# A change to a kernel

A Trainium2 kernel in raw Bass. Each change is traced through the code before it is run; then its result is given, and at the end why.

## The inputs

From the reference program:

~~~python
kernel_name = 'mk_flamingo_gated_d1_seqx_r8_60bf08'
~~~

The reference program's inputs, by name, type and shape:

~~~text
x: float32 [8, 128, 512]
ctx_4096: float32 [8, 128, 512]
g_xattn: float32 [1]
g_ffn: float32 [1]
L0_xattn_Wq: float32 [4096, 512]
L0_xattn_Wk: float32 [1024, 512]
L0_xattn_Wv: float32 [1024, 512]
L0_xattn_Wd: float32 [512, 4096]
L0_ffn_gate_q: int32 [1792, 512]
L0_ffn_gate_absmax: float32 [14336]
L0_ffn_up_q: int32 [1792, 512]
L0_ffn_up_absmax: float32 [14336]
L0_ffn_down_q: int32 [512, 1792]
L0_ffn_down_absmax: float32 [14336]
~~~

## The kernel

This version passes the check below. Parts that the changes do not touch are left out, as marked.

~~~python
from contextlib import ExitStack
import concourse.bass as bass
from concourse import mybir
ALU = mybir.AluOpType
ACT = mybir.ActivationFunctionType
F32 = mybir.dt.float32
F32R = mybir.dt.float32r
I32 = mybir.dt.int32
AX_X = mybir.AxisListType.X
P = 128
B, S, D = 8, 128, 512
TOK = B * S
HALF = TOK // 2
KT = D // P
NG, NE = 8, 4
M = 1792
MT = M // P
# ... lines 18 to 39 stand in the diff
    (12, 13): (0.12190712988376617, -0.16882582008838654),
# ... lines 41 to 44 left out
    (6, 7): (0.09105003625154495, 0.0),
# ... lines 46 to 53 stand in the diff
def flamingo(nc, x, ctx_t, gates, w_groups, ff_q, ff_absmax, out):
    ff_w = nc.dram_tensor("ff_dequantised", (P, FF), F32, kind="Internal").ap()
    with ExitStack() as stack:
        def sb(name, shape, dt=F32, on=None):
            return (on or stack).enter_context(nc.sbuf_tensor(name, shape, dt))
        def sem(name):
            return stack.enter_context(nc.semaphore(name))
        banks = [stack.enter_context(nc.psum_tensor(f"bank{i}", [P, D], F32)) for i in range(8)]
        proj_ps, s_ps, t_ps, o_ps, y_ps = banks[0:2], banks[2:4], banks[4], banks[5], banks[6:8]
        g_ps, u_ps = (banks[2:4], banks[6:8]), (banks[4:6], banks[0:2])
        xs = sb("xs", [P, B, D])
        ln_hi = sb("ln_hi", [P, KT, TOK], F32R)
        ln_lo = sb("ln_lo", [P, KT, TOK], F32R)
        xn = [sb(f"xn{i}", [P, D]) for i in range(2)]
        ident = sb("ident", [P, P])
# ... lines 69 to 77 left out
        attn = ExitStack()
        ctx_hi = sb("ctx_hi", [P, KT, TOK], F32R, attn)
        ctx_lo = sb("ctx_lo", [P, KT, TOK], F32R, attn)
        w_raw = [sb(f"w_raw{i}", [P, PIECE], F32, attn) for i in range(2)]
        w_hi = sb("w_hi", [P, W_G], F32R, attn)
        w_lo = sb("w_lo", [P, W_G], F32R, attn)
        k_hi = sb("k_hi", [P, TOK], F32R, attn)
# ... lines 85 to 92 stand in the diff
        rinv = [sb(f"rinv{i}", [P, NE], F32, attn) for i in range(2)]
# ... lines 94 to 107 stand in the diff
        gu_hi = [sb(f"gu_hi{i}", [P, 2, KT, P], F32R, ffs) for i in range(2)]
        gu_lo = [sb(f"gu_lo{i}", [P, 2, KT, P], F32R, ffs) for i in range(2)]
        silu = [sb(f"silu{i}", [P, HALF], F32, ffs) for i in range(2)]
        dn_raw = [sb(f"dn_raw{i}", [P, D], F32, ffs) for i in range(2)]
        h = sb("h", [P, MT, TOK], F32, ffs)
        dn_hi = [sb(f"dn_hi{i}", [P, D], F32R, ffs) for i in range(2)]
        dn_lo = [sb(f"dn_lo{i}", [P, D], F32R, ffs) for i in range(2)]
# ... lines 115 to 121 stand in the diff
        dn_in = [sem(f"dn_in{i}") for i in range(2)]
        out_done = sem("out_done")
        ident_zero, ident_done, mask_zero, mask_done = sem("ident_zero"), sem("ident_done"), sem("mask_zero"), sem("mask_done")
        half_set, line_at_set, gate_done = sem("half_set"), sem("line_at_set"), sem("gate_done")
        stats_done, mv_done, eps_done, rstd_done = sem("stats_done"), sem("mv_done"), sem("eps_done"), sem("rstd_done")
        xn_done, ln_turned, ln_hi_done, ln_split = sem("xn_done"), sem("ln_turned"), sem("ln_hi_done"), sem("ln_split")
        ctx_hi_done, ctx_split = sem("ctx_hi_done"), sem("ctx_split")
        w_hi_done, w_split = sem("w_hi_done"), sem("w_split")
        proj_done, proj_hi, proj_split = sem("proj_done"), sem("proj_hi"), sem("proj_split")
        s_done, s_masked, max_done, bias_done = sem("s_done"), sem("s_masked"), sem("max_done"), sem("bias_done")
        exp_done, rinv_done, norm_done = sem("exp_done"), sem("rinv_done"), sem("norm_done")
        t_done, pt_hi_done, pt_split = sem("t_done"), sem("pt_hi_done"), sem("pt_split")
        o_done, ot_hi_done, ot_split = sem("o_done"), sem("ot_hi_done"), sem("ot_split")
        y_done, y_added = sem("y_done"), sem("y_added")
        qc_done, act_lines, pool_lines = sem("qc_done"), sem("act_lines"), sem("pool_lines")
        env_step, env_done, w_scaled = sem("env_step"), sem("env_done"), sem("w_scaled")
# ... lines 138 to 140 left out
        down_done, fin_ready, fin_done = sem("down_done"), sem("fin_ready"), sem("fin_done")
        def f32(ap):
            return ap.bitcast(F32)
        def flat(tile):
            return tile[:, :, :].rearrange("p a b -> p (a b)")
        def flat4(tile):
            return tile[:, :, :, :].rearrange("p a k m -> p (a k m)")
# ... lines 148 to 179 stand in the diff
            else:
                dve.wait_ge(x_in[b], 16)
            nc.vector.bn_stats(stats[:, b, :], xs[:, b, :]).then_inc(stats_done, 1)
            dve.wait_ge(stats_done, done + b + 1)
            nc.vector.bn_aggr(mv[:, b, :], stats[:, b, :]).then_inc(mv_done, 1)
            dve.wait_ge(mv_done, done + b + 1)
            nc.vector.tensor_scalar(eps_var[:, b:b + 1], mv[:, b, 1:2], EPS, None, ALU.add).then_inc(eps_done, 1)
        def ln_power(pool, done, b):
            pool.wait_ge(eps_done, done + b + 1)
            nc.gpsimd.tensor_tensor(rstd[:, b:b + 1], eps_var[:, b:b + 1], minus_half[:, b:b + 1], ALU.pow).then_inc(rstd_done, 1)
        def ln_norm(dve, done, b):
            dve.wait_ge(rstd_done, done + b + 1)
            wait_past(dve, ln_turned, done + b - 1)
            nc.vector.tensor_scalar(xn[b % 2][:, :], xs[:, b, :], mv[:, b, 0:1], rstd[:, b:b + 1],
                                    ALU.subtract, ALU.mult).then_inc(xn_done, 1)
        def ln_turn(pe, done, b):
# ... lines 196 to 219 stand in the diff
            def load_absmax(c):
                for i in range(2):
                    sp.dma_start(absmax[64 * i:64 * (i + 1), :],
                                 ff_absmax[i, bass.ds(c * CH, CH)].partition_broadcast(64)).then_inc(absmax_in, 16)
            def store(c):
                sp.wait_ge(w_scaled, c + 1)
                sp.dma_start(ff_w[:, bass.ds(c * CH, CH)], w_out[:, :]).then_inc(w_stored, 16)
# ... lines 227 to 230 left out
            with sp.Fori(0, CHUNKS - 3) as c:
# ... lines 232 to 243 stand in the diff
                sp.dma_start(gu_raw[i][:, :], ff_w[:, bass.ds(j * FF_J, 2 * D)]).then_inc(gu_in[i], 16)
            def load_dn(j, i, free):
# ... lines 246 to 254 stand in the diff
            with sp.Fori(1, MT // 2) as jj:
                for i in range(2):
                    load_dn(jj * 2 + i, i, True)
            for b in range(B):
                sp.wait_ge(fin_done, b + 1)
                sp.dma_start(out[b], xs[:, b, :]).then_inc(out_done, 16)
            sp.wait_ge(out_done, 16 * B)
        @block.gpsimd
# ... lines 263 to 269 stand in the diff
                nc.gpsimd.tensor_tensor(lo, raw, f32(piece(p, w_raw, w_hi)[1]), ALU.subtract).then_inc(w_split, 1)
            def next_w(g, p, last):
# ... lines 272 to 278 stand in the diff
                                        ALU.mult).then_inc(norm_done, 1)
            def scale(c, i, ahead):
                pool.wait_ge(qc_done, c + (1 + ahead))
                pool.wait_ge(absmax_in, (c + 1) * 32)
                wait_past(pool, w_stored, c * 16)
# ... lines 284 to 315 stand in the diff
            pool.wait_ge(ident_zero, 1)
            nc.gpsimd.affine_select(out=ident[:, :], in_=ident[:, :], compare_op=ALU.not_equal, fill=1.0, base=0,
                                    pattern=[[-1, P]], channel_multiplier=1).then_inc(ident_done, 1)
            pool.wait_ge(mask_zero, 1)
# ... lines 320 to 344 stand in the diff
            with pool.Fori(0, MT // 2) as jj:
                for i in range(2):
# ... lines 347 to 375 stand in the diff
                for key in ACT_LINES:
                    fn = ACT.Relu if key == (8, 9) else ACT.Identity
# ... lines 378 to 414 stand in the diff
                for b in range(B):
                    slot(g, b, False)
            def high_gu(j, i, pair):
                act.wait_ge(gu_in[i], (pair + 1) * 16)
# ... lines 419 to 427 stand in the diff
                    wait_past(act, h_done, 2 * j + (t - 1))
                    nc.scalar.activation(silu[t][:, :], g_ps[i][t][:, :], ACT.Silu).then_inc(silu_done, 1)
            def down_parts(jj, i):
# ... lines 431 to 433 left out
                nc.scalar.activation(dn_hi[i][:, :], dn_raw[i][:, :], ACT.Copy).then_inc(dn_hi_done, 1)
# ... lines 435 to 447 left out
            with act.Fori(1, MT // 2) as jj:
                for i in range(2):
# ... lines 450 to 458 stand in the diff
                nc.vector.tensor_tensor(prob[i][:, :, :], s_ps[i][:, :].rearrange("p (e k) -> p e k", e=NE),
                                        mask[:, :].unsqueeze(1).to_broadcast([P, NE, P]), ALU.add).then_inc(s_masked, 1)
# ... lines 461 to 463 left out
                nc.vector.tensor_scalar(bias[i][:, :], bias[i][:, :], -SCALE, None, ALU.mult).then_inc(bias_done, 1)
# ... lines 465 to 476 stand in the diff
                                               ALU.mult, ALU.add).then_inc(y_added, 1)
# ... lines 478 to 489 stand in the diff
                nc.vector.tensor_tensor(low[:, :], low[:, :], line[i][4, 5][:, :], ALU.min).then_inc(env_step, 1)
                dve.wait_ge(env_step, c * 6 + 3)
                nc.vector.tensor_tensor(up[:, :], up[:, :], line[i][12, 13][:, :], ALU.max).then_inc(env_step, 1)
                dve.wait_ge(env_step, c * 6 + 4)
                nc.vector.scalar_tensor_tensor(low[:, :], q_c[i][:, :], LINE[6, 7][0], low[:, :],
# ... lines 495 to 550 stand in the diff
                slot(0, b, False)
# ... lines 552 to 558 stand in the diff
                for i in range(2):
# ... lines 560 to 575 left out
        def _(pe):
            def product(dst, terms):
                for i, (a_hi, a_lo, b_hi, b_lo) in enumerate(terms):
                    nc.tensor.matmul(dst, a_hi, b_lo, start=(i == 0), stop=False)
# ... lines 580 to 608 stand in the diff
                wait_past(pe, pt_split, n)
                for e in range(NE):
                    mm = nc.tensor.transpose(t_ps[:, e * P:(e + 1) * P], prob[i][:, e, :], ident[:, :])
                mm.then_inc(t_done, 1)
# ... lines 613 to 656 stand in the diff
                for b in range(B):
                    slot(g, b, False)
            for b in range(B + Y_LAG):
                slot(NG - 1, b, True)
            def hidden_tile(i, a, t):
                cols = slice(t * HALF, (t + 1) * HALF)
                product((g_ps, u_ps)[a][i][t][:, :], [(gu_hi[i][:, a, k, :], gu_lo[i][:, a, k, :], ln_hi[:, k, cols], ln_lo[:, k, cols])
                                                      for k in range(KT)]).then_inc((g_done, u_done)[a], 1)
# ... lines 665 to 670 left out
# ... lines 671 to 679 stand in the diff
# ... lines 680 to 685 left out
            def down(jj, first, last):
                for i in range(2):
# ... lines 688 to 690 left out
                    for b in range(B):
# ... lines 692 to 694 left out
                        mm = nc.tensor.matmul(banks[b][:, :], h_hi[i][:, toks], dn_hi[i][:, :], start=False, stop=(last and i == 1))
# ... lines 696 to 703 left out
_INS = ['x', 'ctx_4096', 'g_xattn', 'g_ffn', 'L0_xattn_Wq', 'L0_xattn_Wk', 'L0_xattn_Wv', 'L0_xattn_Wd',
        'L0_ffn_gate_q', 'L0_ffn_gate_absmax', 'L0_ffn_up_q', 'L0_ffn_up_absmax', 'L0_ffn_down_q', 'L0_ffn_down_absmax']
def lay_out(x, ctx_4096, g_xattn, g_ffn, L0_xattn_Wq, L0_xattn_Wk, L0_xattn_Wv, L0_xattn_Wd,
# ... lines 707 to 713 stand in the diff
    gu_absmax = [a.reshape(MT, P, KT, 2).transpose(3, 0, 2, 1).reshape(2, MT, D) for a in (L0_ffn_gate_absmax, L0_ffn_up_absmax)]
    down_absmax = L0_ffn_down_absmax.reshape(D, MT, 2).transpose(2, 1, 0)
# ... lines 716 to 734 left out
~~~

## The check

Each version is built for the chip and then run in the instruction-level simulator with its race detector on. The run must end, and the outputs must be finite and agree with the reference within bounds. A version can fail by a data race, a semaphore race, a deadlock, NaN or inf, wrong values, a read of memory that it has not written, or a refusal by the build. The simulator fills memory that was never written with NaN and refuses most reads of bytes that still belong to an earlier tile.

## Change 1, to the kernel above

~~~diff
--- before.py
+++ after.py
@@ -18,22 +18,28 @@
 SCALE = float(P) ** -0.5
 EPS = 1e-5
 MASKED = -3.0e38
-W_Q = KT * NE * P
-W_KV = 2 * KT * P
+W_QH = KT * 2 * P
+W_K = KT * P
 W_D = NE * D
-W_G = W_KV + W_Q + W_D
-PIECE = (W_Q + W_KV) // 2
-PIECES = 4
-PIECE_COLS = ((W_Q + W_KV, W_D // 2), (W_Q + W_KV + W_D // 2, W_D // 2), (0, PIECE), (PIECE, PIECE))
+W_G = 2 * W_QH + 2 * W_K + W_D
+PIECE_COLS = ((W_G - W_D, W_D // 2), (W_G - W_D // 2, W_D // 2), (2 * W_QH, W_K), (2 * W_QH + W_K, W_K), (0, W_QH), (W_QH, W_QH))
+PIECES, PIECES_AHEAD = 6, 4
+PIECE = W_D // 2
+FIRST_PIECES = (4, 5, 2, 3)
+PIECES_AT = {2: (0, 1), 3: (2,), 4: (3,), 5: (4,), 6: (5,)}
 FF_J = 3 * D
 FF = MT * FF_J
 CHUNKS = NG * B
 CH = FF // CHUNKS
+T_LAG, O_LAG, Y_LAG, TURN_LAG = 1, 2, 3, 5
 LN_T = B
-T_LAG, O_LAG, Y_LAG, ADD_LAG, TURN_LAG = 1, 2, 3, 4, 6
-PROJ_AT = {1: (0,), 2: (1,), 3: (2, 3, 4, 5), 7: (6, 7, 8, 9, 10, 11)}
-PROJ, PROJ_OWN, PROJ_AHEAD = 12, 6, 6
-CHUNKS_AT = {1: (0,), 2: (1,), 3: (2, 3), 4: (4,), 7: (5, 6, 7)}
+TILES = (("q", 1, 0), ("k", 1), ("q", 1, 1), ("v", 1), ("q", 2, 0), ("v", 2), ("q", 2, 1), ("v", 3), ("q", 3, 0), ("q", 3, 1),
+         ("k", 0), ("q", 0, 0), ("v", 0), ("q", 0, 1))
+TILES_AT = ((0, 1), (2, 3), (4, 5), (6, 7), (8,), (9, 10), (11, 12), (13,))
+PROJ, PROJ_AHEAD = len(TILES), 4
+PROJ_OWN = PROJ - PROJ_AHEAD
+FIRST_TILES = (11, 13, 10, 12)
+PAIR = 2 * P
 LINE = {
     (8, 9): (0.08134990185499191, -0.001769605907611549),
     (10, 11): (0.0918029248714447, -0.029296472668647766),
@@ -46,8 +52,12 @@
 }
 ACT_LINES = ((8, 9), (14, 15), (0, 1), (10, 11))
 POOL_LINES = ((2, 3), (4, 5), (12, 13))
-def proj_tiles(b, last):
-    return tuple(n for n in PROJ_AT.get(b, ()) if n < PROJ_OWN or not last)
+def tile_no(*tile):
+    return TILES.index(tile)
+def slot_tiles(b, last):
+    return tuple(n for n in (TILES_AT[b] if b < B else ()) if n < PROJ_OWN or not last)
+def second_tile(b, last):
+    return slot_tiles(b - 1, last)[1:] if b else ()
 def wait_past(engine, semaphore, count):
     if not isinstance(count, int) or count > 0:
         engine.wait_ge(semaphore, count)
@@ -85,8 +95,8 @@
         k_lo = sb("k_lo", [P, TOK], F32R, attn)
         v_hi = sb("v_hi", [P, B, P], F32R, attn)
         v_lo = sb("v_lo", [P, B, P], F32R, attn)
-        q_hi = sb("q_hi", [P, NE, HALF], F32R, attn)
-        q_lo = sb("q_lo", [P, NE, HALF], F32R, attn)
+        q_hi = sb("q_hi", [P, 2, NE, PAIR], F32R, attn)
+        q_lo = sb("q_lo", [P, 2, NE, PAIR], F32R, attn)
         prob = [sb(f"prob{i}", [P, NE, P], F32, attn) for i in range(2)]
         bias = [sb(f"bias{i}", [P, NE], F32, attn) for i in range(2)]
         rsum = [sb(f"rsum{i}", [P, NE], F32, attn) for i in range(2)]
@@ -94,14 +104,14 @@
         q_raw = sb("q_raw", [P, CH], I32, attn)
         absmax = sb("absmax", [P, CH], F32, attn)
         q_c = [sb(f"q_c{i}", [P, CH], F32, attn) for i in range(2)]
-        line = [{k: sb(f"line{k[0]}_{i}", [P, CH], F32, attn) for k in LINE if k != (6, 7)} for i in range(2)]
         w_out = sb("w_out", [P, CH], F32, attn)
         with ExitStack() as first:
             ctx_raw = sb("ctx_raw", [P, KT, TOK], F32, first)
-        pt_hi = [sb(f"pt_hi{i}", [P, NE, P], F32R, attn) for i in range(2)]
-        pt_lo = [sb(f"pt_lo{i}", [P, NE, P], F32R, attn) for i in range(2)]
-        ot_hi = [sb(f"ot_hi{i}", [P, NE, P], F32R, attn) for i in range(2)]
-        ot_lo = [sb(f"ot_lo{i}", [P, NE, P], F32R, attn) for i in range(2)]
+        line = [{k: sb(f"line{k[0]}_{i}", [P, CH], F32, attn) for k in LINE if k != (6, 7)} for i in range(2)]
+        pt_hi = sb("pt_hi", [P, NE, P], F32R, attn)
+        pt_lo = sb("pt_lo", [P, NE, P], F32R, attn)
+        ot_hi = sb("ot_hi", [P, NE, P], F32R, attn)
+        ot_lo = sb("ot_lo", [P, NE, P], F32R, attn)
         attn.close()
         ffs = ExitStack()
         gu_raw = [sb(f"gu_raw{i}", [P, 2 * D], F32, ffs) for i in range(2)]
@@ -115,7 +125,7 @@
         h_hi = [sb(f"h_hi{i}", [P, TOK], F32R, ffs) for i in range(2)]
         h_lo = [sb(f"h_lo{i}", [P, TOK], F32R, ffs) for i in range(2)]
         ffs.close()
-        x_in, ctx_in, gates_in = [sem(f"x_in{b}") for b in range(B)], sem("ctx_in"), sem("gates_in")
+        x_in, ctx_in, gates_in = [sem(f"x_in{b}") for b in range(B)], [sem(f"ctx_in{k}") for k in range(KT)], sem("gates_in")
         w_in = [sem(f"w_in{i}") for i in range(2)]
         q_in, absmax_in, w_stored = sem("q_in"), sem("absmax_in"), sem("w_stored")
         gu_in = [sem(f"gu_in{i}") for i in range(2)]
@@ -148,32 +158,40 @@
         def h_cols(j, t=None):
             at, n = (j * TOK, TOK) if t is None else (j * TOK + t * HALF, HALF)
             return h[:, :, :].rearrange("p j t -> p (j t)")[:, bass.ds(at, n)]
+        def wq(w, kt, e):
+            at = e // 2 * W_QH + (kt * 2 + e % 2) * P
+            return w[:, at:at + P]
         def wk(w, kt):
-            return w[:, W_Q + kt * P:W_Q + (kt + 1) * P]
+            return w[:, 2 * W_QH + kt * P:2 * W_QH + (kt + 1) * P]
         def wv(w, kt):
-            return w[:, W_Q + (KT + kt) * P:W_Q + (KT + kt + 1) * P]
-        def wq(w, kt, e):
-            at = kt * NE * P + e * P
-            return w[:, at:at + P]
+            return w[:, 2 * W_QH + W_K + kt * P:2 * W_QH + W_K + (kt + 1) * P]
         def wd(w, e):
-            at = W_KV + W_Q + e * D
+            at = W_G - W_D + e * D
             return w[:, at:at + D]
+        def proj_src(n, bank):
+            return bank[:, 0:PAIR] if TILES[n][0] == "v" else bank[:, :]
         def proj_dst(n, v, k, q):
-            if n < 2:
-                return v[:, n * 4:(n + 1) * 4, :].rearrange("p b d -> p (b d)")
-            if n < 10:
-                return q[:, (n - 2) % 4, :]
-            return k[:, (n - 10) * HALF:(n - 9) * HALF]
+            kind, at = TILES[n][:2]
+            if kind == "v":
+                return v[:, at * 2:(at + 1) * 2, :].rearrange("p b d -> p (b d)")
+            if kind == "k":
+                return k[:, at * HALF:(at + 1) * HALF]
+            heads = TILES[n][2] * 2
+            return q[:, at % 2, heads:heads + 2, :].rearrange("p e t -> p (e t)")
+        def made(g, n):
+            return g * PROJ + (PROJ_AHEAD + n)
         def nproj(g, n):
             return g * PROJ + (PROJ_AHEAD + n + 1)
         def npiece(g, p):
-            return g * PIECES + (p + 3)
+            return g * PIECES + (PIECES_AHEAD + p - 1)
         def piece(p, raw, w):
             at, n = PIECE_COLS[p]
             return raw[p % 2][:, 0:n], w[:, at:at + n]
         def batch_of(g, b, lag):
             n = g * B + (b - lag)
             return None if isinstance(n, int) and not 0 <= n < NG * B else n
+        def ln_bank(done, b):
+            return (proj_ps if done else y_ps)[b % 2]
         def ln_stats(dve, done, b):
             if done:
                 dve.wait_ge(y_added, (NG - 1) * B + b + 1)
@@ -196,24 +214,29 @@
             pe.wait_ge(xn_done, done + b + 1)
             wait_past(pe, ln_split, done + b - 1)
             for k in range(KT):
-                mm = nc.tensor.transpose(banks[b % 2][:, k * P:(k + 1) * P], xn[b % 2][:, k * P:(k + 1) * P], ident[:, :])
+                mm = nc.tensor.transpose(ln_bank(done, b)[:, k * P:(k + 1) * P], xn[b % 2][:, k * P:(k + 1) * P], ident[:, :])
             mm.then_inc(ln_turned, 1)
         def ln_high(act, done, b):
             act.wait_ge(ln_turned, done + b + 1)
-            nc.scalar.activation(ln_hi[:, :, b * P:(b + 1) * P], banks[b % 2][:, :].rearrange("p (k t) -> p k t", k=KT),
+            nc.scalar.activation(ln_hi[:, :, b * P:(b + 1) * P], ln_bank(done, b)[:, :].rearrange("p (k t) -> p k t", k=KT),
                                  ACT.Copy).then_inc(ln_hi_done, 1)
         def ln_low(dve, done, b):
             dve.wait_ge(ln_hi_done, done + b + 1)
             at = slice(b * P, (b + 1) * P)
-            nc.vector.tensor_tensor(ln_lo[:, :, at], banks[b % 2][:, :].rearrange("p (k t) -> p k t", k=KT),
+            nc.vector.tensor_tensor(ln_lo[:, :, at], ln_bank(done, b)[:, :].rearrange("p (k t) -> p k t", k=KT),
                                     f32(ln_hi[:, :, at]), ALU.subtract).then_inc(ln_split, 1)
         block = stack.enter_context(nc.Block())
         @block.sync
         def _(sp):
-            for b in range(B):
+            def load_x(b):
                 sp.dma_start(xs[:, b, :], x[b]).then_inc(x_in[b], 16)
+            for b in range(4):
+                load_x(b)
+            for k in range(KT):
+                sp.dma_start(ctx_raw[:, k, :], ctx_t[k * P:(k + 1) * P, :]).then_inc(ctx_in[k], 16)
+            for b in range(4, B):
+                load_x(b)
             sp.dma_start(gate_raw[:, :], gates.partition_broadcast(P)).then_inc(gates_in, 16)
-            sp.dma_start(ctx_raw[:, :, :], ctx_t.rearrange("(k p) t -> p k t", p=P)).then_inc(ctx_in, 16)
             def load_q(c):
                 wait_past(sp, qc_done, c)
                 sp.dma_start(q_raw[:, :], ff_q[:, bass.ds(c * CH, CH)]).then_inc(q_in, 16)
@@ -232,12 +255,6 @@
                 load_q(c + 3)
                 store(c)
                 load_absmax(c + 1)
-            for c in range(CHUNKS - 3, CHUNKS):
-                store(c)
-                if c + 1 < CHUNKS:
-                    load_absmax(c + 1)
-            sp.wait_ge(w_stored, 16 * CHUNKS)
-            sp.wait_ge(proj_done, nproj(NG - 1, PROJ_OWN - 1))
             def load_gu(j, i, free):
                 if free:
                     sp.wait_ge(gu_split, j - 1)
@@ -246,9 +263,17 @@
                 if free:
                     sp.wait_ge(dn_split, j - 1)
                 sp.dma_start(dn_raw[i][:, :], ff_w[:, bass.ds(j * FF_J + 2 * D, D)]).then_inc(dn_in[i], 16)
+            sp.wait_ge(proj_done, nproj(NG - 1, tile_no("v", 3)))
+            sp.wait_ge(w_stored, 16 * (CHUNKS - 3))
             for i in range(2):
                 load_gu(i, i, False)
+            for c in range(CHUNKS - 3, CHUNKS):
+                store(c)
+                if c + 1 < CHUNKS:
+                    load_absmax(c + 1)
+            for i in range(2):
                 load_dn(i, i, False)
+            sp.wait_ge(w_stored, 16 * CHUNKS)
             with sp.Fori(1, MT // 2) as jj:
                 for i in range(2):
                     load_gu(jj * 2 + i, i, True)
@@ -263,7 +288,8 @@
         def _(pool):
             def load_w(g, p):
                 at, n = PIECE_COLS[p]
-                pool.dma_start(w_raw[p % 2][:, 0:n], w_groups[g + 1 if p >= 2 else g, :, at:at + n]).then_inc(w_in[p % 2], 16)
+                of = g if p < 2 else g + 1
+                pool.dma_start(w_raw[p % 2][:, 0:n], w_groups[of, :, at:at + n]).then_inc(w_in[p % 2], 16)
             def low_w(g, p):
                 raw, lo = piece(p, w_raw, w_lo)
                 pool.wait_ge(w_hi_done, npiece(g, p))
@@ -272,7 +298,7 @@
                 low_w(g, p)
                 if not last:
                     pool.wait_ge(w_split, npiece(g, p))
-                    load_w(g + 1 if p >= 2 else g, (p + 2) % PIECES)
+                    load_w(g + (p + 2) // PIECES, (p + 2) % PIECES)
             def norm(n, i):
                 pool.wait_ge(rinv_done, n + 1)
                 nc.gpsimd.tensor_tensor(prob[i][:, :, :], prob[i][:, :, :], rinv[i][:, :].unsqueeze(2).to_broadcast([P, NE, P]),
@@ -284,32 +310,32 @@
                 pool.wait_ge(env_done, c + 1)
                 nc.gpsimd.tensor_tensor(w_out[:, :], line[i][8, 9][:, :], absmax[:, :], ALU.mult).then_inc(w_scaled, 1)
             def chunk(c, i):
-                if isinstance(c, int) and c == 0:
-                    pool.wait_ge(qc_done, 1)
+                if isinstance(c, int) and c < 2:
+                    pool.wait_ge(qc_done, c + 1)
                 else:
-                    scale(c - 1, 1 - i, 1)
+                    scale(c - 2, i, 2)
                 for key in POOL_LINES:
                     a, o = LINE[key]
                     nc.gpsimd.tensor_scalar(line[i][key][:, :], q_c[i][:, :], a, o, ALU.mult, ALU.add).then_inc(pool_lines, 1)
             def slot(g, b, last):
                 if b < B:
+                    chunk(g * B + b, b % 2)
                     norm(g * B + b, b % 2)
-                for k in CHUNKS_AT.get(b, ()):
-                    if b == 3:
-                        next_w(g, k - 2, last)
-                    chunk(g * B + k, k % 2)
-                if b in (4, 5) and not last:
-                    next_w(g, b - 2, last)
-                if last and 0 <= b - ADD_LAG < B:
-                    ln_power(pool, LN_T, b - ADD_LAG)
+                elif b < B + 2:
+                    scale(g * B + b - 2, b % 2, 0)
+                for p in PIECES_AT.get(b, ()):
+                    if p < 2 or not last:
+                        next_w(g, p, last)
+                if last and 0 <= b - Y_LAG < B:
+                    ln_power(pool, LN_T, b - Y_LAG)
             def low_gu(j, i):
                 pool.wait_ge(gu_hi_done, j + 1)
                 nc.gpsimd.tensor_tensor(flat4(gu_lo[i]), gu_raw[i][:, :], f32(flat4(gu_hi[i])), ALU.subtract).then_inc(gu_split, 1)
             def low_dn(j, i):
                 pool.wait_ge(dn_hi_done, j + 1)
                 nc.gpsimd.tensor_tensor(dn_lo[i][:, :], dn_raw[i][:, :], f32(dn_hi[i][:, :]), ALU.subtract).then_inc(dn_split, 1)
-            load_w(-1, 2)
-            load_w(-1, 3)
+            load_w(-1, FIRST_PIECES[0])
+            load_w(-1, FIRST_PIECES[1])
             nc.gpsimd.memset(ident[:, :], 0.0).then_inc(ident_zero, 1)
             nc.gpsimd.memset(mask[:, :], 0.0).then_inc(mask_zero, 1)
             nc.gpsimd.memset(minus_half[:, :], -0.5).then_inc(half_set, 1)
@@ -320,25 +346,30 @@
             nc.gpsimd.affine_select(out=mask[:, :], in_=mask[:, :], compare_op=ALU.is_ge, fill=MASKED, base=0,
                                     pattern=[[-1, P]], channel_multiplier=1).then_inc(mask_done, 1)
             pool.wait_ge(half_set, 1)
-            for b in range(B):
+            for b in range(3):
                 ln_power(pool, 0, b)
-            for p in range(2):
-                pool.wait_ge(w_split, p + 1)
-                load_w(0, p)
-            for k in range(2):
+            pool.wait_ge(w_split, 1)
+            load_w(-1, FIRST_PIECES[2])
+            ln_power(pool, 0, 3)
+            pool.wait_ge(w_split, 2)
+            load_w(-1, FIRST_PIECES[3])
+            for k in range(0, KT, 2):
                 pool.wait_ge(ctx_hi_done, k + 1)
                 nc.gpsimd.tensor_tensor(ctx_lo[:, k, :], ctx_raw[:, k, :], f32(ctx_hi[:, k, :]), ALU.subtract).then_inc(ctx_split, 1)
+            for b in range(4, B):
+                ln_power(pool, 0, b)
+            for i in range(2):
+                pool.wait_ge(w_split, i + 3)
+                load_w(0, i)
             for b in range(B):
                 slot(0, b, False)
             with pool.Fori(1, NG - 1) as g:
                 for b in range(B):
                     slot(g, b, False)
-            for b in range(B + ADD_LAG):
-                if b == B:
-                    scale(CHUNKS - 1, (CHUNKS - 1) % 2, 0)
-                if b >= B + 2:
-                    low_gu(b - B - 2, b - B - 2)
+            for b in range(B + Y_LAG):
                 slot(NG - 1, b, True)
+                if b >= B + 1:
+                    low_gu(b - B - 1, b - B - 1)
             with pool.Fori(1, MT // 2) as jj:
                 for i in range(2):
                     low_gu(jj * 2 + i, i)
@@ -347,29 +378,32 @@
                     low_dn(jj * 2 + i, i)
         @block.scalar
         def _(act):
+            def high_part(p):
+                raw, hi = piece(p, w_raw, w_hi)
+                nc.scalar.activation(hi, raw, ACT.Copy).then_inc(w_hi_done, 1)
             def high_w(g, p):
-                raw, hi = piece(p, w_raw, w_hi)
-                act.wait_ge(w_in[p % 2], g * (PIECES // 2 * 16) + (p // 2 + 2) * 16)
+                act.wait_ge(w_in[p % 2], g * (PIECES // 2 * 16) + (p // 2 + PIECES_AHEAD // 2) * 16 )
                 if p < 2:
                     wait_past(act, y_done, g * B)
                 else:
-                    wait_past(act, proj_done, nproj(g, PROJ_OWN - 1) if not isinstance(g, int) or g >= 0 else 0)
-                nc.scalar.activation(hi, raw, ACT.Copy).then_inc(w_hi_done, 1)
-            def proj_high(g, n):
-                act.wait_ge(proj_done, nproj(g, n))
-                nc.scalar.activation(proj_dst(n, v_hi, k_hi, q_hi), proj_ps[n % 2][:, :], ACT.Copy).then_inc(proj_hi, 1)
+                    used = {2: ("k", 1), 3: ("v", 3), 4: ("q", 3, 0), 5: ("q", 3, 1)}[p]
+                    act.wait_ge(proj_done, nproj(g, tile_no(*used)))
+                high_part(p)
+            def proj_high(done, n, i):
+                act.wait_ge(proj_done, done + 1)
+                nc.scalar.activation(proj_dst(n, v_hi, k_hi, q_hi), proj_src(n, proj_ps[i]), ACT.Copy).then_inc(proj_hi, 1)
             def exps(n, i):
                 act.wait_ge(bias_done, n + 1)
                 for e in range(NE):
                     ins = nc.scalar.activation(prob[i][:, e, :], prob[i][:, e, :], ACT.Exp, bias=bias[i][:, e:e + 1],
                                                scale=SCALE, accum_out=rsum[i][:, e:e + 1])
                 ins.then_inc(exp_done, 1)
-            def pt_high(n, i):
+            def pt_high(n):
                 act.wait_ge(t_done, n + 1)
-                nc.scalar.activation(flat(pt_hi[i]), t_ps[:, :], ACT.Copy).then_inc(pt_hi_done, 1)
-            def ot_high(n, i):
+                nc.scalar.activation(flat(pt_hi), t_ps[:, :], ACT.Copy).then_inc(pt_hi_done, 1)
+            def ot_high(n):
                 act.wait_ge(o_done, n + 1)
-                nc.scalar.activation(flat(ot_hi[i]), o_ps[:, :], ACT.Copy).then_inc(ot_hi_done, 1)
+                nc.scalar.activation(flat(ot_hi), o_ps[:, :], ACT.Copy).then_inc(ot_hi_done, 1)
             def chunk(c, i):
                 act.wait_ge(qc_done, c + 1)
                 wait_past(act, w_scaled, c - 1)
@@ -378,37 +412,48 @@
                     nc.scalar.activation(line[i][key][:, :], q_c[i][:, :], fn, bias=line_at[:, key[0]:key[0] + 1],
                                          scale=LINE[key][0]).then_inc(act_lines, 1)
             def slot(g, b, last):
-                if (n := batch_of(g, b, O_LAG)) is not None:
-                    ot_high(n, b % 2)
-                if (n := batch_of(g, b, T_LAG)) is not None:
-                    pt_high(n, (b - 1) % 2)
+                for n in second_tile(b, last):
+                    proj_high(made(g, n), n, n % 2)
                 if b < B:
                     exps(g * B + b, b % 2)
-                tiles = proj_tiles(b, last)
-                chunks = CHUNKS_AT.get(b, ())
-                for k in range(max(len(tiles), len(chunks))):
-                    if b == 3 and k < 2:
-                        high_w(g, k)
-                    if k < len(tiles):
-                        proj_high(g, tiles[k])
-                    if k < len(chunks):
-                        chunk(g * B + chunks[k], chunks[k] % 2)
-                if b in (4, 5) and not last:
-                    high_w(g, b - 2)
+                if (n := batch_of(g, b, O_LAG)) is not None:
+                    ot_high(n)
+                if (n := batch_of(g, b, T_LAG)) is not None:
+                    pt_high(n)
+                if b < B:
+                    chunk(g * B + b, b % 2)
+                for n in slot_tiles(b, last)[:1]:
+                    proj_high(made(g, n), n, n % 2)
+                for p in PIECES_AT.get(b, ()):
+                    if p < 2 or not last:
+                        high_w(g, p)
                 if last and 0 <= b - TURN_LAG < B:
                     ln_high(act, LN_T, b - TURN_LAG)
+            def first_piece(i):
+                act.wait_ge(w_in[i % 2], (i // 2 + 1) * 16)
+                high_part(FIRST_PIECES[i])
             act.wait_ge(line_at_set, len(ACT_LINES))
-            for b in range(B):
+            first_piece(0)
+            for b in range(2):
                 ln_high(act, 0, b)
-                if b in (2, 5):
-                    high_w(-1, 2 + b // 3)
-            act.wait_ge(ctx_in, 16)
+            first_piece(1)
+            for b in range(2, 4):
+                ln_high(act, 0, b)
+            first_piece(2)
             for k in range(KT):
+                act.wait_ge(ctx_in[k], 16)
                 nc.scalar.activation(ctx_hi[:, k, :], ctx_raw[:, k, :], ACT.Copy).then_inc(ctx_hi_done, 1)
+                if k < 2:
+                    proj_high(k, FIRST_TILES[k], k)
+            first_piece(3)
+            for b in range(4, 6):
+                ln_high(act, 0, b)
+            for i in range(2):
+                proj_high(2 + i, FIRST_TILES[2 + i], i)
+            for b in range(6, B):
+                ln_high(act, 0, b)
             act.wait_ge(gates_in, 16)
             nc.scalar.activation(gate[:, :], gate_raw[:, :], ACT.Tanh).then_inc(gate_done, 1)
-            for n in range(PROJ_AHEAD):
-                proj_high(-1, PROJ_OWN + n)
             for b in range(B):
                 slot(0, b, False)
             with act.Fori(1, NG - 1) as g:
@@ -419,9 +464,9 @@
                 wait_past(act, u_done, 2 * (j - 1))
                 nc.scalar.activation(flat4(gu_hi[i]), gu_raw[i][:, :], ACT.Copy).then_inc(gu_hi_done, 1)
             for b in range(B + TURN_LAG):
-                if B + 1 <= b < B + 3:
-                    high_gu(b - B - 1, b - B - 1, 0)
                 slot(NG - 1, b, True)
+                if B <= b < B + 2:
+                    high_gu(b - B, b - B, 0)
             def silus(j, i):
                 for t in range(2):
                     act.wait_ge(g_done, 2 * j + (t + 1))
@@ -450,9 +495,9 @@
                     down_parts(jj, i)
         @block.vector
         def _(dve):
-            def proj_low(g, n):
-                dve.wait_ge(proj_hi, nproj(g, n))
-                nc.vector.tensor_tensor(proj_dst(n, v_lo, k_lo, q_lo), proj_ps[n % 2][:, :],
+            def proj_low(done, n, i):
+                dve.wait_ge(proj_hi, done + 1)
+                nc.vector.tensor_tensor(proj_dst(n, v_lo, k_lo, q_lo), proj_src(n, proj_ps[i]),
                                         f32(proj_dst(n, v_hi, k_hi, q_hi)), ALU.subtract).then_inc(proj_split, 1)
             def softmax(n, i):
                 dve.wait_ge(s_done, n + 1)
@@ -465,12 +510,12 @@
             def rinvs(n, i):
                 dve.wait_ge(exp_done, n + 1)
                 nc.vector.reciprocal(rinv[i][:, :], rsum[i][:, :]).then_inc(rinv_done, 1)
-            def pt_low(n, i):
+            def pt_low(n):
                 dve.wait_ge(pt_hi_done, n + 1)
-                nc.vector.tensor_tensor(flat(pt_lo[i]), t_ps[:, :], f32(flat(pt_hi[i])), ALU.subtract).then_inc(pt_split, 1)
-            def ot_low(n, i):
+                nc.vector.tensor_tensor(flat(pt_lo), t_ps[:, :], f32(flat(pt_hi)), ALU.subtract).then_inc(pt_split, 1)
+            def ot_low(n):
                 dve.wait_ge(ot_hi_done, n + 1)
-                nc.vector.tensor_tensor(flat(ot_lo[i]), o_ps[:, :], f32(flat(ot_hi[i])), ALU.subtract).then_inc(ot_split, 1)
+                nc.vector.tensor_tensor(flat(ot_lo), o_ps[:, :], f32(flat(ot_hi)), ALU.subtract).then_inc(ot_split, 1)
             def add_y(n, b):
                 dve.wait_ge(y_done, n + 1)
                 nc.vector.scalar_tensor_tensor(xs[:, b, :], y_ps[b % 2][:, :], gate[:, 0:1], xs[:, b, :],
@@ -478,12 +523,14 @@
             def codes(c, i):
                 dve.wait_ge(q_in, (c + 1) * 16)
                 nc.vector.tensor_scalar(q_c[i][:, :], q_raw[:, :], -7.0, None, ALU.add).then_inc(qc_done, 1)
-            def envelope(c, i):
+            def envelope(c, i, steps):
                 up, low = line[i][8, 9], line[i][0, 1]
-                dve.wait_ge(act_lines, (c + 1) * 4)
-                nc.vector.tensor_tensor(up[:, :], up[:, :], line[i][14, 15][:, :], ALU.max).then_inc(env_step, 1)
-                dve.wait_ge(pool_lines, (c + 1) * 3)
-                nc.vector.tensor_tensor(low[:, :], low[:, :], line[i][2, 3][:, :], ALU.min).then_inc(env_step, 1)
+                if steps == "first":
+                    dve.wait_ge(act_lines, (c + 1) * 4)
+                    nc.vector.tensor_tensor(up[:, :], up[:, :], line[i][14, 15][:, :], ALU.max).then_inc(env_step, 1)
+                    dve.wait_ge(pool_lines, (c + 1) * 3)
+                    nc.vector.tensor_tensor(low[:, :], low[:, :], line[i][2, 3][:, :], ALU.min).then_inc(env_step, 1)
+                    return
                 dve.wait_ge(env_step, c * 6 + 1)
                 nc.vector.tensor_tensor(up[:, :], up[:, :], line[i][10, 11][:, :], ALU.max).then_inc(env_step, 1)
                 dve.wait_ge(env_step, c * 6 + 2)
@@ -495,56 +542,66 @@
                                                ALU.mult, ALU.min).then_inc(env_step, 1)
                 dve.wait_ge(env_step, c * 6 + 6)
                 nc.vector.scalar_tensor_tensor(up[:, :], low[:, :], 0.0, up[:, :], ALU.min, ALU.add).then_inc(env_done, 1)
-            def chunk(c, i):
-                envelope(c, i)
-                if not isinstance(c, int) or c + 2 < CHUNKS:
-                    codes(c + 2, i)
             def slot(g, b, last):
                 if b < B:
                     softmax(g * B + b, b % 2)
-                if (n := batch_of(g, b, O_LAG)) is not None:
-                    ot_low(n, b % 2)
-                if (n := batch_of(g, b, T_LAG)) is not None:
-                    pt_low(n, (b - 1) % 2)
-                if (n := batch_of(g, b, ADD_LAG)) is not None:
-                    add_y(n, (b - ADD_LAG) % B)
+                for n in second_tile(b, last):
+                    proj_low(made(g, n), n, n % 2)
+                env = batch_of(g, b, 1) if b <= B else None
+                if env is not None:
+                    envelope(env, (b - 1) % 2, "first")
+                if (n := batch_of(g, b, Y_LAG)) is not None:
+                    add_y(n, (b - Y_LAG) % B)
                 if b < B:
                     rinvs(g * B + b, b % 2)
-                if last and 0 <= b - ADD_LAG < B:
-                    ln_stats(dve, LN_T, b - ADD_LAG)
-                if last and 0 <= b - ADD_LAG - 1 < B:
-                    ln_norm(dve, LN_T, b - ADD_LAG - 1)
-                if last and 0 <= b - TURN_LAG - 1 < B:
-                    ln_low(dve, LN_T, b - TURN_LAG - 1)
-                tiles = proj_tiles(b, last)
-                chunks = CHUNKS_AT.get(b, ())
-                for k in range(max(len(tiles), len(chunks))):
-                    if k < len(tiles):
-                        proj_low(g, tiles[k])
-                    if k < len(chunks):
-                        chunk(g * B + chunks[k], chunks[k] % 2)
-            def low_first_w(p):
-                raw, lo = piece(p, w_raw, w_lo)
-                dve.wait_ge(w_hi_done, p - 1)
-                nc.vector.tensor_tensor(lo, raw, f32(piece(p, w_raw, w_hi)[1]), ALU.subtract).then_inc(w_split, 1)
+                if (n := batch_of(g, b, O_LAG)) is not None:
+                    ot_low(n)
+                if (n := batch_of(g, b, T_LAG)) is not None:
+                    pt_low(n)
+                if last and 0 <= b - Y_LAG < B:
+                    ln_stats(dve, LN_T, b - Y_LAG)
+                if last and 0 <= b - Y_LAG - 1 < B:
+                    ln_norm(dve, LN_T, b - Y_LAG - 1)
+                if env is not None:
+                    envelope(env, (b - 1) % 2, "rest")
+                if b < (B - 1 if last else B):
+                    codes(g * B + b + 1, (b + 1) % 2)
+                for n in slot_tiles(b, last)[:1]:
+                    proj_low(made(g, n), n, n % 2)
+                if last and 0 <= b - TURN_LAG < B:
+                    ln_low(dve, LN_T, b - TURN_LAG)
+            def first_piece(i):
+                raw, lo = piece(FIRST_PIECES[i], w_raw, w_lo)
+                dve.wait_ge(w_hi_done, i + 1)
+                nc.vector.tensor_tensor(lo, raw, f32(piece(FIRST_PIECES[i], w_raw, w_hi)[1]), ALU.subtract).then_inc(w_split, 1)
             for key in ACT_LINES:
                 nc.vector.memset(line_at[:, key[0]:key[0] + 1], LINE[key][1]).then_inc(line_at_set, 1)
-            for b in range(B + 3):
+            def first_ln(b):
                 if b < B:
                     ln_stats(dve, 0, b)
                 if 1 <= b <= B:
                     ln_norm(dve, 0, b - 1)
-                if b >= 3:
-                    ln_low(dve, 0, b - 3)
-                if b in (6, 9):
-                    low_first_w(2 + b // 9)
-            for c in range(2):
-                codes(c, c)
-            for k in range(2, KT):
+                if b >= 2:
+                    ln_low(dve, 0, b - 2)
+            for b in range(3):
+                first_ln(b)
+            first_piece(0)
+            first_ln(3)
+            first_piece(1)
+            first_ln(4)
+            first_piece(2)
+            for k in range(1, KT, 2):
                 dve.wait_ge(ctx_hi_done, k + 1)
                 nc.vector.tensor_tensor(ctx_lo[:, k, :], ctx_raw[:, k, :], f32(ctx_hi[:, k, :]), ALU.subtract).then_inc(ctx_split, 1)
-            for n in range(PROJ_AHEAD):
-                proj_low(-1, PROJ_OWN + n)
+                proj_low(k // 2, FIRST_TILES[k // 2], k // 2)
+            first_piece(3)
+            for b in range(5, 8):
+                first_ln(b)
+            for i in range(2):
+                proj_low(2 + i, FIRST_TILES[2 + i], i)
+            for b in range(8, B + 2):
+                first_ln(b)
+            codes(0, 0)
             dve.wait_ge(gate_done, 1)
             dve.wait_ge(mask_done, 1)
             for b in range(B):
@@ -552,7 +609,7 @@
             with dve.Fori(1, NG - 1) as g:
                 for b in range(B):
                     slot(g, b, False)
-            for b in range(B + TURN_LAG + 1):
+            for b in range(B + TURN_LAG):
                 slot(NG - 1, b, True)
             dve.wait_ge(w_stored, 16 * CHUNKS)
             with dve.Fori(0, MT // 2) as jj:
@@ -580,29 +637,32 @@
                     nc.tensor.matmul(dst, a_lo, b_hi, start=False, stop=False)
                     mm = nc.tensor.matmul(dst, a_hi, b_hi, start=False, stop=(i == len(terms) - 1))
                 return mm
-            def project(g, n):
-                pe.wait_ge(proj_split, nproj(g, n) - 2) if not (isinstance(g, int) and nproj(g, n) <= 2) else None
-                dst = proj_ps[n % 2]
-                if n < 2:
-                    for t in range(4):
-                        toks = slice((n * 4 + t) * P, (n * 4 + t + 1) * P)
+            def project(done, n, i):
+                wait_past(pe, proj_split, done - 1)
+                kind, at = TILES[n][:2]
+                dst = proj_ps[i]
+                if kind == "v":
+                    for t in range(2):
+                        toks = slice((at * 2 + t) * P, (at * 2 + t + 1) * P)
                         mm = product(dst[:, t * P:(t + 1) * P],
                                      [(ctx_hi[:, k, toks], ctx_lo[:, k, toks], wv(w_hi, k), wv(w_lo, k)) for k in range(KT)])
-                elif n < 10:
-                    cols = slice(HALF, TOK) if n < PROJ_OWN else slice(0, HALF)
-                    e = (n - 2) % 4
-                    mm = product(dst[:, :], [(wq(w_hi, k, e), wq(w_lo, k, e), ln_hi[:, k, cols], ln_lo[:, k, cols]) for k in range(KT)])
+                elif kind == "q":
+                    cols = slice(at * PAIR, (at + 1) * PAIR)
+                    for t in range(2):
+                        e = TILES[n][2] * 2 + t
+                        mm = product(dst[:, t * PAIR:(t + 1) * PAIR],
+                                     [(wq(w_hi, k, e), wq(w_lo, k, e), ln_hi[:, k, cols], ln_lo[:, k, cols]) for k in range(KT)])
                 else:
-                    cols = slice((n - 10) * HALF, (n - 9) * HALF)
+                    cols = slice(at * HALF, (at + 1) * HALF)
                     mm = product(dst[:, :], [(wk(w_hi, k), wk(w_lo, k), ctx_hi[:, k, cols], ctx_lo[:, k, cols]) for k in range(KT)])
                 mm.then_inc(proj_done, 1)
             def scores(n, b):
                 wait_past(pe, s_masked, n - 1)
-                at = slice(b % 4 * P, (b % 4 + 1) * P)
+                at = slice(b % 2 * P, (b % 2 + 1) * P)
                 keys = slice(b * P, (b + 1) * P)
                 for e in range(NE):
                     mm = product(s_ps[b % 2][:, e * P:(e + 1) * P],
-                                 [(q_hi[:, e, at], q_lo[:, e, at], k_hi[:, keys], k_lo[:, keys])])
+                                 [(q_hi[:, b // 2 % 2, e, at], q_lo[:, b // 2 % 2, e, at], k_hi[:, keys], k_lo[:, keys])])
                 mm.then_inc(s_done, 1)
             def turn(n, i):
                 pe.wait_ge(norm_done, n + 1)
@@ -613,44 +673,50 @@
             def attend(n, b):
                 pe.wait_ge(pt_split, n + 1)
                 wait_past(pe, ot_split, n)
-                product(o_ps[:, :], [(v_hi[:, b, :], v_lo[:, b, :], flat(pt_hi[b % 2]), flat(pt_lo[b % 2]))]).then_inc(o_done, 1)
+                product(o_ps[:, :], [(v_hi[:, b, :], v_lo[:, b, :], flat(pt_hi), flat(pt_lo))]).then_inc(o_done, 1)
             def out_project(n, b):
                 pe.wait_ge(ot_split, n + 1)
                 wait_past(pe, y_added, n - 1)
-                product(y_ps[b % 2][:, :], [(ot_hi[b % 2][:, e, :], ot_lo[b % 2][:, e, :], wd(w_hi, e), wd(w_lo, e))
+                product(y_ps[b % 2][:, :], [(ot_hi[:, e, :], ot_lo[:, e, :], wd(w_hi, e), wd(w_lo, e))
                                             for e in range(NE)]).then_inc(y_done, 1)
+            q_for = {0: -1, 2: tile_no("q", 1, 1), 4: tile_no("q", 2, 1), 6: tile_no("q", 3, 1)}
+            v_for = {0: tile_no("v", 0) - PROJ, 2: tile_no("v", 1), 4: tile_no("v", 2), 6: tile_no("v", 3)}
+            pieces_for = {tile_no("k", 0): 2, tile_no("q", 0, 0): 4, tile_no("q", 0, 1): 5}
             def slot(g, b, last):
                 if b < B:
-                    if b == 0:
-                        pe.wait_ge(proj_split, nproj(g, -1))
-                    if b == 4:
-                        pe.wait_ge(proj_split, nproj(g, PROJ_OWN - 1))
+                    if b in q_for:
+                        pe.wait_ge(proj_split, nproj(g, q_for[b]))
                     scores(g * B + b, b)
-                if (n := batch_of(g, b, O_LAG)) is not None:
-                    if b - O_LAG in (0, 4):
-                        pe.wait_ge(proj_split, nproj(g, (b - O_LAG) // 4))
-                    attend(n, (b - O_LAG) % B)
-                if (n := batch_of(g, b, T_LAG)) is not None:
-                    turn(n, (b - T_LAG) % 2)
-                for t in proj_tiles(b, last):
-                    if t == PROJ_OWN:
-                        pe.wait_ge(w_split, npiece(g, 3))
-                    project(g, t)
-                if last and 0 <= b - TURN_LAG < 5:
-                    ln_turn(pe, LN_T, b - TURN_LAG)
                 if (n := batch_of(g, b, Y_LAG)) is not None:
                     if b == Y_LAG:
                         pe.wait_ge(w_split, npiece(g, 1))
                     out_project(n, (b - Y_LAG) % B)
+                if (n := batch_of(g, b, O_LAG)) is not None:
+                    if b >= O_LAG and b - O_LAG in v_for:
+                        pe.wait_ge(proj_split, nproj(g, v_for[b - O_LAG]))
+                    attend(n, (b - O_LAG) % B)
+                if (n := batch_of(g, b, T_LAG)) is not None:
+                    turn(n, (b - T_LAG) % 2)
+                for t in slot_tiles(b, last):
+                    if t in pieces_for:
+                        pe.wait_ge(w_split, npiece(g, pieces_for[t]))
+                    project(made(g, t), t, t % 2)
+                if last and 0 <= b - TURN_LAG < 6:
+                    ln_turn(pe, LN_T, b - TURN_LAG)
             pe.wait_ge(ident_done, 1)
-            for b in range(B):
+            for b in range(2):
+                ln_turn(pe, 0, b)
+            pe.wait_ge(ln_split, 2)
+            for i in range(PROJ_AHEAD):
+                if i == 2:
+                    for b in range(2, 4):
+                        ln_turn(pe, 0, b)
+                    pe.wait_ge(ctx_split, KT)
+                pe.wait_ge(w_split, i + 1)
+                project(i, FIRST_TILES[i], i % 2)
+            for b in range(4, B):
                 ln_turn(pe, 0, b)
             pe.wait_ge(ln_split, B)
-            pe.wait_ge(w_split, 2)
-            for n in range(PROJ_AHEAD):
-                if n == NE:
-                    pe.wait_ge(ctx_split, KT)
-                project(-1, PROJ_OWN + n)
             for b in range(B):
                 slot(0, b, False)
             with pe.Fori(1, NG - 1) as g:
@@ -671,9 +737,8 @@
             pe.wait_ge(gu_split, 1)
             pe.wait_ge(ln_split, LN_T + B // 2)
             hidden_tile(0, 0, 0)
-            ln_turn(pe, LN_T, 5)
+            ln_turn(pe, LN_T, 6)
             hidden_tile(0, 1, 0)
-            ln_turn(pe, LN_T, 6)
             ln_turn(pe, LN_T, 7)
             pe.wait_ge(ln_split, LN_T + B)
             hidden_tile(0, 0, 1)
@@ -707,7 +772,7 @@
             L0_ffn_gate_q, L0_ffn_gate_absmax, L0_ffn_up_q, L0_ffn_up_absmax, L0_ffn_down_q, L0_ffn_down_absmax):
     import numpy as np
     kv = [w.reshape(NG, P, KT, P).transpose(0, 3, 2, 1).reshape(NG, P, KT * P) for w in (L0_xattn_Wk, L0_xattn_Wv)]
-    wq = L0_xattn_Wq.reshape(NG, NE * P, KT, P).transpose(0, 3, 2, 1).reshape(NG, P, KT * NE * P)
+    wq = L0_xattn_Wq.reshape(NG, 2, 2 * P, KT, P).transpose(0, 4, 1, 3, 2).reshape(NG, P, KT * NE * P)
     wd = L0_xattn_Wd.reshape(D, NG, NE, P).transpose(1, 3, 2, 0).reshape(NG, P, NE * D)
     gu = [q.reshape(MT, P, KT, P).transpose(3, 0, 2, 1).reshape(P, MT, D) for q in (L0_ffn_gate_q, L0_ffn_up_q)]
     down = L0_ffn_down_q.reshape(D, MT, P).transpose(2, 1, 0)
~~~

### Trace

1. Inventory, in diff order.
 - Constants: weights recut into six pieces (`PIECES, PIECES_AHEAD = 6, 4`, `PIECE = W_D // 2`, `FIRST_PIECES = (4, 5, 2, 3)`); 14 projection tiles, 4 ahead; new lags.
 - Buffers: `q_hi/q_lo` become [P,2,NE,PAIR]; `line` moves behind `ctx_raw`; `pt_*`, `ot_*` become single.
 - Semaphores: `ctx_in` per k. Helpers: `nproj`, `made`, `npiece`, `ln_bank` (y_ps at first, proj_ps at the end).
 - SP: x and ctx loads interleaved; first gu loads before the last three stores.
 - Pool: `load_w`, `next_w`, `chunk` (lag 2), startup. ACT: `high_w`, `first_piece`, slot order. DVE: split envelope, `codes` one ahead. PE: `project`, `scores`, waits, startup. Host: Wq layout.

2. Space and aliasing. `ctx_raw` is 4·1024·4 = 16384 bytes; `line` is 14 tiles of CH = 336 fp32, 18816 bytes, over the same start. Can a line write meet a ctx read? ACT's first line write follows `exps(0)`, which depends on `s_done`, and PE passed `pe.wait_ge(ctx_split, KT)` earlier. Pool's first line write waits `qc_done` 1, and `codes(0, 0)` follows `proj_low(2 + i, ...)`, which also descends from that PE wait. Closed.

3. FFN aliasing. `gu_raw` and `gu_hi` lie over ctx_hi. The last ctx read in the last group is tile ("v",3), number 7, and `sp.wait_ge(proj_done, nproj(NG - 1, tile_no("v", 3)))` covers it. The loads for j = 0, 1 read ff_w columns below 3072, while 61 stored chunks reach 20496. This holds.

4. Startup. PE turns 0 and 1, then projects tiles 11 and 13 after `w_split` 1 and 2. DVE's `first_ln(3)` and `first_piece(1)` need only ACT's `ln_high` 0 and 1 and its second piece. Pool reloads raw buffer 0 after `w_split` 1 and buffer 1 after 2. ctx k = 0, 2 go to Pool and 1, 3 to DVE, giving `ctx_split` 4. `ln_turn(4)` follows project 3, with `xn` 4 coming from `first_ln(5)`. No cycle appears.

5. Chunk pipeline. `chunk(c)` on Pool first scales c-2: `qc_done` c+1, `w_stored` (c-2)·16, `env_done` c-1, then line[i] is rewritten. ACT waits `w_scaled` c-1. `codes(c+1)` follows envelope c-1, which waited for both sets of line readers of that q_c. Last: scales 62 and 63 at b = 8 and 9. The counts agree.

6. Projection counts. `made(0,0)` = 4, equal to the four startup projections. q pair 0 is rewritten by tile 4 in slot 2, after scores 0 and 1 in PE order. v0 is fourth at startup; `nproj(0,-2)` is 3, but `q_for[0]` has already waited for 4. Fine.

7. Piece counts: do the weight waits match the increments? `first_piece` runs four times, so after startup `w_hi_done` = 4 and `w_split` = 4. Per raw buffer: w_in[0] receives pieces 4 and 2 (16, 32), then `load_w(0, 0)` raises it to 48. w_in[1] receives 5 and 3, then piece 1, also 48.

8. Group 0, piece 0 on ACT: `act.wait_ge(w_in[p % 2], g * (PIECES // 2 * 16) + (p // 2 + PIECES_AHEAD // 2) * 16 )` gives 0 + (0+2)·16 = 32. That value was already reached by piece 2 at startup; piece 0 needs 48. The other wait, `wait_past(act, y_done, g * B)`, is 0 and emits nothing. ACT's read of w_raw[0] is therefore not ordered after the piece 0 DMA. The Trainium skill's DMA page says only the full completion count means the data landed.

9. Does `npiece` make up for it? It returns g·6 + (4 + p - 1), so `npiece(0,0)` = 3. Piece 0 is the fifth high part, so the needed value is 5. Pool's `low_w` waits `w_hi_done` ≥ 3, met at startup. It then reads w_hi columns 3072..4095, which ACT writes in its own slot 2 with `high_part`. In that slot Pool passes `norm(2)` after `rinv_done` 3, which depends on `exps(2)`; ACT does `exps(2)` before `high_w`, after `ot_high`, `pt_high`, its chunk and a projection. Nothing orders Pool's read after ACT's write.

10. Followed further. `next_w` waits `w_split` 3, already met, then issues `load_w(0, 2)` into w_raw[0]. ACT's read of piece 0 and Pool's own subtraction need not be finished when that DMA writes. PE's `pe.wait_ge(w_split, npiece(g, 1))` is 4, also met at startup, so in slot 3 `out_project` may read W_D columns of w_hi and w_lo that ACT and Pool have not written. Those columns hold NaN until then.

11. A middle trip, g = 3, p = 2: ACT's wait is 3·48 + 3·16 = 192. w_in[0] loads before this piece: 2 + 3·3 + 1 = 12, or 192; this piece itself makes 208. It is short by one load again. `npiece(3,2)` = 23, while the piece is number 4 + 18 + 3 = 25. The shortage is constant: two pieces in `npiece`, one load in `w_in`. In the old code `p + 3` with two startup pieces made piece 0 the third, which was right.

12. Late LayerNorm: `ln_bank(LN_T, 0)` is bank 0, turned in PE slot 5. Tile 8 also used bank 0, and `project` of tile 9 waits only for the split of tile 7. `ln_norm(LN_T, 0)` precedes `proj_low` of tile 8 in DVE slot 4, and PE's other slot 5 waits (`s_masked`, `ot_split`, `y_added`, `pt_split`, `norm_done`, `ln_split`) are met by work before that split. So bank 0 can be written while ACT or DVE still reads tile 8: a second, much later race. Bank 1 in slot 6 is covered by `q_for[6]`.

13. Weighing. Startup and projection order hold, and no cycle was found. The first fault is in group 0, slot 2: the piece waits are met by earlier increments, leaving w_raw and w_hi accesses on Pool, ACT and the DMA queue unordered on every schedule. A read of memory not yet written, or wrong values, may follow through `out_project`, but the missing order comes first. The forecast is a data race.

Verdict before the run: it fails with a data race (chance of passing: 2 in 100).

### Result

The version failed with a data race.

~~~text
RaceCondition: Single-core race (core 0)
READ(w_raw0) without proper synchronization with prior op WRITE(w_raw0) that updates w_in0 to 48, but this READ only waited on w_in0 >= 32. The prior op is SDMA packets on SWDGE queue 0 (qPoolDynamic) engines 0,1,2,3,4,5,6,7,8,9,10,11,12,13,14,15 (#4 on engine 0).
Prior Instruction I-234 :  PL DMACopy wait:S[w_split]>=3 out=[dt.float32@w_raw0_set:[[1024, 128], [1, 1024]]] in=[dt.float32@in_w_groups_set+3072:[[5120, 128], [1, 1024]]] queue=qPoolDynamic mode=Copy oob_is_err=True cce_op=AluOpType.bypass single_packet=False ant_dge_precooked=False  update:S[w_in0]+=16
Current Instruction I-259 :  PL TensorTensor wait:S[w_hi_done]>=3 out=[dt.float32r@w_lo_set+3072:[[5120, 128], [1, 1024]]] in=[dt.float32@w_raw0_set:[[1024, 128], [1, 1024]], dt.float32@w_hi_set+3072:[[5120, 128], [1, 1024]]] op=AluOpType.subtract  update:S[w_split]++1
~~~

## Trying a fix

Steps 8 and 9 found this: I-234 brings `w_in0` to 48, yet I-259 waits `w_hi_done` >= 3 and inherits only `w_in0` >= 32. The repair must count each piece itself in both formulas. Step 12's unordered reuse of bank 0 is mended too, by a `proj_split` wait.

~~~diff
--- before.py
+++ after.py
@@ -184,5 +184,5 @@
             return g * PROJ + (PROJ_AHEAD + n + 1)
         def npiece(g, p):
-            return g * PIECES + (PIECES_AHEAD + p - 1)
+            return g * PIECES + (PIECES_AHEAD + p + 1)
         def piece(p, raw, w):
             at, n = PIECE_COLS[p]
@@ -383,5 +383,5 @@
                 nc.scalar.activation(hi, raw, ACT.Copy).then_inc(w_hi_done, 1)
             def high_w(g, p):
-                act.wait_ge(w_in[p % 2], g * (PIECES // 2 * 16) + (p // 2 + PIECES_AHEAD // 2) * 16 )
+                act.wait_ge(w_in[p % 2], g * (PIECES // 2 * 16) + (p // 2 + PIECES_AHEAD // 2 + 1) * 16)
                 if p < 2:
                     wait_past(act, y_done, g * B)
@@ -703,4 +703,6 @@
                     project(made(g, t), t, t % 2)
                 if last and 0 <= b - TURN_LAG < 6:
+                    if b == TURN_LAG:
+                        pe.wait_ge(proj_split, nproj(g, tile_no("q", 3, 0)))
                     ln_turn(pe, LN_T, b - TURN_LAG)
             pe.wait_ge(ident_done, 1)
~~~

Piece 0 of group 0 now waits for `w_in0` 48 and counts as the fifth part; g = 3, p = 2 gives 208 and 25. The stronger waits could deadlock, but PE needs pieces 1, 2, 4 and 5 only one or two slots after Pool splits them. Tile 8's split lies in DVE slot 4, so PE's new slot 5 wait closes no cycle. A fault in later, never-reached code remains the main risk. Chance of passing: 85 in 100.

The patched version passed the check.

The run confirms that the three hunks together pass the check; it tested none alone, and the patched version was not run on a chip. The patch cures the reported fault: both formulas now name the piece's own count. The wait added for step 12 holds turn 0 of the late LayerNorm until tile 8 is split, which orders the reuse of bank 0 after its last reads.

## Why change 1 failed

The rule is the Trainium skill's DMA page: only the full completion count means the data has landed. Both `+ 1` terms are needed, since correcting `npiece` alone would leave Pool with ACT's short load wait. In the kernel before, one startup load per buffer made both thresholds right. A chip would be exposed too (not run). Pool could also subtract a part of w_hi that ACT has not written.

The trace in hindsight. The forecast of the trace was right, and by the real cause. Steps 7 to 9 decided it.

Step 4 is false in "need only ACT's `ln_high` 0 and 1 and its second piece": `first_ln(3)` also waits x_in[3], Pool's rstd_done 3 and PE's ln_turned 1.

Step 9 is false if "ACT does `exps(2)` before `high_w`, after `ot_high`" is read as the place of `exps`: in ACT's slot, `exps` precedes `ot_high` and `pt_high`.

The second fault in step 12 recounts correctly: project 9 waits for 12 + 14g splits, which is tile 7. The failing run stopped earlier, so no run shows it. The patched version lacks it, through its wait on `proj_split` before the first late turn. Steps 10 and 11 stand by the code; the NaN of step 10 was not seen in a run.

To carry over. When a change alters how many pieces are loaded before the loop, recount every semaphore threshold that numbers those pieces, per buffer and per semaphore, for the first piece inside the loop.
